# A change to a kernel

A Trainium2 kernel in Tile for eight cores. Each change is traced through the code before it is run; then its result is given, and at the end why.

## The inputs

From the reference program:

~~~python
kernel_name = 'mk_macaron_d1_jaxref_r8_86c20f'
~~~

The reference program's inputs, by name, type and shape, before any split over the cores:

~~~text
L0_attn_x: bfloat16 [4, 512, 512]
L0_attn_Wqkv: bfloat16 [512, 384]
L0_attn_bqkv: bfloat16 [384]
L0_attn_Wo: bfloat16 [128, 512]
L0_attn_bo: bfloat16 [512]
L0_ffn_router_w: bfloat16 [512, 16]
L0_ffn_router_b: bfloat16 [16]
L0_ffn_router_bias: bfloat16 [16]
L0_ffn_ew1: bfloat16 [16, 512, 128]
L0_ffn_eb1: bfloat16 [16, 128]
L0_ffn_ew2: bfloat16 [16, 512, 128]
L0_ffn_eb2: bfloat16 [16, 128]
L0_ffn_ew3: bfloat16 [16, 128, 512]
L0_ffn_eb3: bfloat16 [16, 512]
L0_ffn_sw1: bfloat16 [512, 256]
L0_ffn_sb1: bfloat16 [256]
L0_ffn_sw2: bfloat16 [512, 256]
L0_ffn_sb2: bfloat16 [256]
L0_ffn_sw3: bfloat16 [256, 512]
L0_ffn_sb3: bfloat16 [512]
~~~

## The kernel

This version passes the check below.

~~~python
import concourse.bass as bass
from concourse import mybir
from concourse.libnrt import ArmIdentity, get_dma_mask_from_physical, logical_to_physical_core_id
from concourse.masks import make_identity
BF = mybir.dt.bfloat16
F32 = mybir.dt.float32
U32 = mybir.dt.uint32
ALU = mybir.AluOpType
ACT = mybir.ActivationFunctionType
AX = mybir.AxisListType
ET = mybir.EngineType
E = 16
D = 512
NEXP = 16
def input_shard_spec():
    return {"L0_attn_x": (("core_a", "core_b"), "hbm", None)}
def kernel(tc, ins, outs):
    nc = tc.nc
    out = outs[0]
    g = {k[3:]: v for k, v in ins.items()}
    with (
        tc.sbuf_pool(name="const", bufs=1) as cp,
        tc.sbuf_pool(name="work", bufs=2) as wp,
        tc.sbuf_pool(name="big", bufs=1) as bp,
        tc.psum_pool(name="ps", bufs=2) as pp,
    ):
        x0 = bp.tile([128, 2, D], BF, name="x0")
        nc.sync.dma_start(out=x0[:], in_=g["attn_x"][0, :, :].rearrange("(p j) d -> p j d", j=2))
        rw = cp.tile([128, 4, E], BF, name="rw")
        nc.scalar.dma_start(out=rw[:], in_=g["ffn_router_w"][:, :].rearrange("(p k) e -> p k e", k=4))
        rows = cp.tile([1, 16 + 384], BF, name="rows")
        nc.scalar.dma_start(out=rows[:, 0:16], in_=g["ffn_router_b"][:].unsqueeze(0))
        nc.scalar.dma_start(out=rows[:, 16:400], in_=g["attn_bqkv"][:].unsqueeze(0))
        rbias = cp.tile([128, E], BF, name="rbias")
        nc.gpsimd.dma_start(out=rbias[:], in_=g["ffn_router_bias"][:].partition_broadcast(128))
        sw1 = cp.tile([128, 4, 256], BF, name="sw1")
        sw2 = cp.tile([128, 4, 256], BF, name="sw2")
        sw3 = cp.tile([128, 2, D], BF, name="sw3")
        nc.sync.dma_start(out=sw1[:], in_=g["ffn_sw1"][:, :].rearrange("(p k) i -> p k i", k=4))
        nc.sync.dma_start(out=sw2[:], in_=g["ffn_sw2"][:, :].rearrange("(p k) i -> p k i", k=4))
        nc.sync.dma_start(out=sw3[:], in_=g["ffn_sw3"][:, :].rearrange("(p k) i -> p k i", k=2))
        sb = cp.tile([128, 2, 2], BF, name="sb")
        nc.scalar.dma_start(out=sb[:, 0, :], in_=g["ffn_sb1"][:].rearrange("(p k) -> p k", k=2))
        nc.scalar.dma_start(out=sb[:, 1, :], in_=g["ffn_sb2"][:].rearrange("(p k) -> p k", k=2))
        eb12 = cp.tile([16, 2, 128], BF, name="eb12")
        nc.scalar.dma_start(out=eb12[:, 0, :], in_=g["ffn_eb1"][:, :])
        nc.scalar.dma_start(out=eb12[:, 1, :], in_=g["ffn_eb2"][:, :])
        b3 = cp.tile([17, D], BF, name="b3")
        nc.scalar.dma_start(out=b3[0:16, :], in_=g["ffn_eb3"][:, :])
        nc.scalar.dma_start(out=b3[16:17, :], in_=g["ffn_sb3"][:].unsqueeze(0))
        wqkv = cp.tile([128, 4, 384], BF, name="wqkv")
        nc.gpsimd.dma_start(out=wqkv[:], in_=g["attn_Wqkv"][:, :].rearrange("(p k) i -> p k i", k=4))
        wo = cp.tile([128, D], BF, name="wo")
        nc.gpsimd.dma_start(out=wo[:], in_=g["attn_Wo"][:, :])
        bo = cp.tile([128, D], BF, name="bo")
        nc.gpsimd.dma_start(out=bo[:], in_=g["attn_bo"][:].partition_broadcast(128))
        w1, w2, w3 = [], [], []
        NCH = 4
        for c in range(4):
            for nm, lst in (("ew1", w1), ("ew2", w2)):
                t = cp.tile([128, NCH, 4, 128], BF, name=f"{nm}_{c}")
                nc.sync.dma_start(out=t[:], in_=g["ffn_" + nm][c * NCH:(c + 1) * NCH, :, :].rearrange("e (p k) i -> p e k i", k=4))
                lst += [t[:, i] for i in range(NCH)]
            t = cp.tile([128, NCH, D], BF, name=f"ew3_{c}")
            nc.sync.dma_start(out=t[:], in_=g["ffn_ew3"][c * NCH:(c + 1) * NCH, :, :].rearrange("e p d -> p e d"))
            w3 += [t[:, i] for i in range(NCH)]
        ident = cp.tile([128, 128], BF, name="ident")
        make_identity(nc, ident[:])
        ones = cp.tile([128, 256], BF, name="ones")
        nc.vector.memset(ones[:], 1.0)
        mhalf = cp.tile([128, 2], F32, name="mhalf")
        nc.vector.memset(mhalf[:], -0.5)
        iota = cp.tile([128, E], F32, name="iota")
        nc.gpsimd.iota(iota[:], pattern=[[1, E]], base=0, channel_multiplier=0, allow_small_or_imprecise_dtypes=True)
        gT = cp.tile([17, 256], BF, name="gT")
        nc.vector.memset(gT[:], 1.0)
        bps = pp.tile([128, 2, E], F32, name="bps", tag="misc")
        for i in range(2):
            nc.tensor.matmul(bps[:, i, :], eb12[:, i, :], ident[0:16, 0:16], start=True, stop=True)
        b12 = cp.tile([128, 2, E], F32, name="b12")
        nc.vector.tensor_copy(b12[:], bps[:])
        qps = pp.tile([128, 2], F32, name="qps", tag="misc")
        for i in range(2):
            nc.tensor.matmul(qps[:, i:i + 1], rows[0:1, 16 + 128 * i:16 + 128 * (i + 1)], ones[0:1, 0:1], start=True, stop=True)
        qkb = cp.tile([128, 2], F32, name="qkb")
        scale = 128 ** -0.5
        nc.vector.tensor_scalar(qkb[:, 0:1], qps[:, 0:1], scale, None, ALU.mult)
        nc.vector.tensor_copy(qkb[:, 1:2], qps[:, 1:2])
        def layernorm_T(xt, nm):
            xT = wp.tile([128, 4, 256], BF, name="xT", tag="xT")
            mv = wp.tile([128, 2, 2], F32, name="mv", tag="mv")
            for j in range(2):
                st = wp.tile([128, 6], F32, name="st", tag="st")
                nc.vector.bn_stats(st[:], xt[:, j, :])
                nc.vector.bn_aggr(mv[:, j, :], st[:])
            ve = wp.tile([128, 2], F32, name="ve", tag="ve")
            nc.vector.tensor_scalar(ve[:], mv[:, :, 1], 1e-5, None, ALU.add)
            rstd = wp.tile([128, 2], F32, name="rstd", tag="rstd")
            nc.gpsimd.tensor_tensor(rstd[:], ve[:], mhalf[:], ALU.pow)
            for j in range(2):
                xn = wp.tile([128, D], BF, name="xn", tag="xn")
                nc.vector.tensor_scalar(xn[:], xt[:, j, :], mv[:, j, 0:1], rstd[:, j:j + 1], ALU.subtract, ALU.mult)
                tp = pp.tile([128, 4, 128], BF, name="tp", tag="misc")
                xv = xn[:].rearrange("t (p k) -> t k p", k=4)
                for k in range(4):
                    nc.tensor.transpose(tp[:, k, :], xv[:, k, :], ident[:])
                if j == 0:
                    nc.vector.tensor_copy(xT[:, :, j * 128:(j + 1) * 128], tp[:])
                else:
                    nc.scalar.copy(xT[:, :, j * 128:(j + 1) * 128], tp[:])
            return xT
        def ffn(xt, xT, xo):
            lp = pp.tile([128, 2, E], F32, name="lp", tag="misc")
            for j in range(2):
                for k in range(4):
                    nc.tensor.matmul(lp[:, j, :], xT[:, k, j * 128:(j + 1) * 128], rw[:, k, :], start=(k == 0), stop=False)
                nc.tensor.matmul(lp[:, j, :], ones[0:1, 0:128], rows[0:1, 0:16], start=False, stop=True)
            nmx = wp.tile([128, 2], F32, name="nmx", tag="nmx")
            nc.vector.tensor_reduce(nmx[:], lp[:], AX.X, ALU.max, negate=True)
            ex = wp.tile([128, 2, E], F32, name="ex", tag="ex")
            sm = wp.tile([128, 2], F32, name="sm", tag="sm")
            for j in range(2):
                nc.scalar.activation(ex[:, j, :], lp[:, j, :], ACT.Exp, bias=nmx[:, j:j + 1], accum_out=sm[:, j:j + 1])
            rs = wp.tile([128, 2], F32, name="rs", tag="rs")
            nc.vector.reciprocal(rs[:], sm[:])
            gate = wp.tile([128, 2, E], BF, name="gate", tag="gate")
            for j in range(2):
                sc = wp.tile([128, E], F32, name="sc", tag="sc")
                nc.vector.scalar_tensor_tensor(sc[:], ex[:, j, :], rs[:, j:j + 1], rbias[:], ALU.mult, ALU.add)
                m8 = wp.tile([128, 8], F32, name="m8", tag="m8")
                nc.vector.max(m8[:], sc[:])
                i8 = wp.tile([128, 8], U32, name="i8", tag="i8")
                nc.vector.max_index(i8[:], m8[:], sc[:])
                f2 = wp.tile([128, 2], F32, name="f2", tag="f2")
                nc.vector.tensor_copy(f2[:], i8[:, 0:2])
                eq = wp.tile([128, E], F32, name="eq", tag="eq")
                nc.vector.tensor_scalar(eq[:], iota[:], f2[:, 0:1], None, ALU.is_equal)
                mk = wp.tile([128, E], F32, name="mk", tag="mk")
                nc.vector.scalar_tensor_tensor(mk[:], iota[:], f2[:, 1:2], eq[:], ALU.is_equal, ALU.add)
                nc.vector.tensor_tensor(gate[:, j, :], mk[:], sc[:], ALU.mult)
            gp = pp.tile([16, 256], BF, name="gp", tag="misc")
            for j in range(2):
                nc.tensor.transpose(gp[:, j * 128:(j + 1) * 128], gate[:, j, :], ident[:])
            nc.vector.tensor_copy(gT[0:16, :], gp[:])
            yp = [pp.tile([128, D], F32, name=f"yp{j}", tag=f"yp{j}", bufs=1) for j in range(2)]
            units = [("s", i) for i in range(2)] + [("e", i) for i in range(NEXP)]
            for u, (kind, i) in enumerate(units):
                hp = pp.tile([128, 2, 256], F32, name="hp", tag="hp")
                for m in range(2):
                    for k in range(4):
                        if kind == "s":
                            w = (sw1, sw2)[m][:, k, :].rearrange("p (q s) -> p s q", s=2)[:, i, :]
                        else:
                            w = (w1, w2)[m][i][:, k, :]
                        nc.tensor.matmul(hp[:, m, :], w, xT[:, k, :], start=(k == 0), stop=(k == 3))
                bb = (sb[:, 0, i:i + 1], sb[:, 1, i:i + 1]) if kind == "s" else (b12[:, 0, i:i + 1], b12[:, 1, i:i + 1])
                s = wp.tile([128, 256], BF, name="s", tag="s")
                nc.scalar.activation(s[:], hp[:, 0, :], ACT.Silu, bias=bb[0])
                h = wp.tile([128, 256], BF, name="h", tag="h")
                nc.vector.scalar_tensor_tensor(h[:], hp[:, 1, :], bb[1], s[:], ALU.add, ALU.mult)
                if kind == "e":
                    gb = pp.tile([128, 256], F32, name="gb", tag="misc")
                    nc.tensor.matmul(gb[:], ident[0:16, i:i + 1].to_broadcast([16, 128]), gT[0:16, :], start=True, stop=True)
                    hg = wp.tile([128, 256], BF, name="hg", tag="hg")
                    nc.vector.tensor_tensor(hg[:], h[:], gb[:], ALU.mult)
                    h, w = hg, w3[i]
                else:
                    w = sw3[:, i, :]
                for j in range(2):
                    nc.tensor.matmul(yp[j][:], h[:, j * 128:(j + 1) * 128], w, start=(u == 0), stop=False)
            for j in range(2):
                nc.tensor.matmul(yp[j][:], gT[:, j * 128:(j + 1) * 128], b3[:], start=False, stop=True)
                nc.vector.scalar_tensor_tensor(xo[:, j, :], yp[j][:], 0.5, xt[:, j, :], ALU.mult, ALU.add)
        x1 = bp.tile([128, 2, D], F32, name="x1")
        ffn(x0, layernorm_T(x0, "a"), x1)
        xT = layernorm_T(x1, "b")
        x1b = bp.tile([128, 2, D], F32, name="x1b")
        for j in range(2):
            nc.gpsimd.tensor_tensor(x1b[:, j, :], x1[:, j, :], bo[:], ALU.add)
        qT = bp.tile([128, 256], BF, name="qT")
        kv = [bp.tile([128, 512], BF, name=f"kv{i}") for i in range(2)]
        hp = pp.tile([128, 2, 256], F32, name="hp", tag="hp")
        for m in range(2):
            for k in range(4):
                nc.tensor.matmul(hp[:, m, :], wqkv[:, k, m * 128:(m + 1) * 128], xT[:, k, :], start=(k == 0), stop=(k == 3))
        vp = pp.tile([128, 2, 128], F32, name="vp", tag="misc")
        for j in range(2):
            for k in range(4):
                nc.tensor.matmul(vp[:, j, :], xT[:, k, j * 128:(j + 1) * 128], wqkv[:, k, 256:384], start=(k == 0), stop=False)
            nc.tensor.matmul(vp[:, j, :], ones[0:1, 0:128], rows[0:1, 16 + 256:16 + 384], start=False, stop=True)
        nc.vector.tensor_scalar(kv[0][:, 0:256], hp[:, 1, :], qkb[:, 1:2], None, ALU.add)
        nc.scalar.activation(qT[:], hp[:, 0, :], ACT.Identity, bias=qkb[:, 0:1], scale=scale)
        nc.vector.tensor_copy(kv[0][:, 256:512], vp[:].rearrange("p j d -> p (j d)"))
        gath = bp.tile([128, 7, 2 * D], BF, name="gath")
        with tc.collective(replica_groups=[list(range(8))], shared_outs=[kv[1][:], gath[:]], sems=2) as cc:
            recv, recv2 = cc.sems
            for arm in tc.SwitchCoreId([ET.Pool], n=128):
                me = arm.logical % 8
                peer = logical_to_physical_core_id(arm.logical - me + (me ^ 1), 0)
                mask = get_dma_mask_from_physical(arm.pa.phys, peer)
                cc.remote_dma(kv[1][:], kv[0][:], remote_sem=recv, pid=peer % 8, routing_id=arm.pa.rid, dma_engine_mask=mask)
                cc.wait_inc(recv, bin(mask).count("1"), acquire=[kv[1][:]])
            pT = bp.tile([128, 4, 256], BF, name="pT")
            rsum = wp.tile([128, 2], F32, name="rsum", tag="rsum")
            for j in range(2):
                sp = pp.tile([128, 512], F32, name="sp", tag="hp")
                for h in range(2):
                    nc.tensor.matmul(sp[:, h * 256:(h + 1) * 256], qT[:, j * 128:(j + 1) * 128], kv[h][:, 0:256], start=True, stop=True)
                nm = wp.tile([128, 1], F32, name="nm", tag="nm")
                nc.vector.tensor_reduce(nm[:], sp[:], AX.X, ALU.max, negate=True)
                p = wp.tile([128, 512], BF, name="p", tag="p")
                nc.scalar.activation(p[:], sp[:], ACT.Exp, bias=nm[:], accum_out=rsum[:, j:j + 1])
                tp = pp.tile([128, 4, 128], BF, name="tp", tag="misc")
                for k in range(4):
                    nc.tensor.transpose(tp[:, k, :], p[:, k * 128:(k + 1) * 128], ident[:])
                nc.vector.tensor_copy(pT[:, :, j * 128:(j + 1) * 128], tp[:])
            rinv = wp.tile([128, 2], F32, name="rinv", tag="rinv")
            nc.vector.reciprocal(rinv[:], rsum[:])
            op = pp.tile([128, 256], F32, name="op", tag="misc")
            for k in range(4):
                nc.tensor.matmul(op[:], kv[k // 2][:, 256 + (k % 2) * 128:256 + (k % 2 + 1) * 128], pT[:, k, :], start=(k == 0), stop=(k == 3))
            oT = bp.tile([128, 256], BF, name="oT")
            nc.vector.tensor_copy(oT[:], op[:])
            x2 = bp.tile([128, 2, D], F32, name="x2")
            for j in range(2):
                ap = pp.tile([128, 512], F32, name="ap", tag="hp")
                nc.tensor.matmul(ap[:], oT[:, j * 128:(j + 1) * 128], wo[:], start=True, stop=True)
                nc.vector.scalar_tensor_tensor(x2[:, j, :], ap[:], rinv[:, j:j + 1], x1b[:, j, :], ALU.mult, ALU.add)
            res = bp.tile([128, 2, D], BF, name="res")
            ffn(x2, layernorm_T(x2, "c"), res)
            for arm in tc.SwitchCoreId([ET.Pool], n=128):
                me = arm.logical % 8
                base = arm.logical - me
                root = logical_to_physical_core_id(base, 0)
                if me:
                    mask = get_dma_mask_from_physical(arm.pa.phys, root)
                    cc.remote_dma(gath[:, me - 1, :], res[:].rearrange("p j d -> p (j d)"), remote_sem=recv2, pid=root % 8, routing_id=arm.pa.rid, dma_engine_mask=mask)
                else:
                    n = sum(bin(get_dma_mask_from_physical(logical_to_physical_core_id(base + r, 0), root)).count("1") for r in range(1, 8))
                    cc.wait_inc(recv2, n, acquire=[gath[:]])
        pid = nc.sync.partition_id()
        o = out[:, :, :].rearrange("b (h p j) d -> (b h) p (j d)", h=2, j=2)
        nc.sync.dma_start(out=o[0], in_=res[:].rearrange("p j d -> p (j d)"), cond=(pid == 0))
        nc.sync.dma_start(out=o[1:8].rearrange("r p f -> p r f"), in_=gath[:], cond=(pid == 0))
~~~

## The check

Each version is built for the chip and then run in the instruction-level simulator with its race detector on. The run must end, and the outputs must be finite and agree with the reference within bounds. A version can fail by a data race, a semaphore race, a deadlock, NaN or inf, wrong values, a read of memory that it has not written, or a refusal by the build. The simulator fills memory that was never written with NaN and refuses most reads of bytes that still belong to an earlier tile. Tile gives a tile its slot at its first write; tiles of one tag take their slots in the order in which the code first writes them, while other ready work may be reordered; a deadlock over slots is found when the kernel is built.

## Change 1, to the kernel above

~~~diff
--- before.py
+++ after.py
@@ -1,7 +1,8 @@
 import concourse.bass as bass
 from concourse import mybir
 from concourse.libnrt import ArmIdentity, get_dma_mask_from_physical, logical_to_physical_core_id
-from concourse.masks import make_identity
+import ml_dtypes
+import numpy as np
 BF = mybir.dt.bfloat16
 F32 = mybir.dt.float32
 U32 = mybir.dt.uint32
@@ -11,7 +12,7 @@
 ET = mybir.EngineType
 E = 16
 D = 512
-NEXP = 16
+NBASE = 3
 def input_shard_spec():
     return {"L0_attn_x": (("core_a", "core_b"), "hbm", None)}
 def kernel(tc, ins, outs):
@@ -25,6 +26,14 @@
         tc.psum_pool(name="ps", bufs=2) as pp,
     ):
         x0 = bp.tile([128, 2, D], BF, name="x0")
+        nc.scalar.preload_act_table_set("natural_log_exp_and_others")
+        cst = np.zeros((128, 144), dtype=np.float32)
+        cst[:, :128] = np.eye(128)
+        cst[:, 128:144] = np.arange(16)
+        ident = cp.tile([128, 144], BF, name="ident")
+        nc.scalar.dma_start(out=ident[:], in_=nc.inline_tensor(cst.astype(ml_dtypes.bfloat16), name="cst")[:, :])
+        iotac = cp.tile([128, 1], F32, name="iotac")
+        nc.scalar.dma_start(out=iotac[:], in_=nc.inline_tensor(np.arange(128, dtype=np.float32).reshape(128, 1), name="iotac")[:, :])
         nc.sync.dma_start(out=x0[:], in_=g["attn_x"][0, :, :].rearrange("(p j) d -> p j d", j=2))
         rw = cp.tile([128, 4, E], BF, name="rw")
         nc.scalar.dma_start(out=rw[:], in_=g["ffn_router_w"][:, :].rearrange("(p k) e -> p k e", k=4))
@@ -54,31 +63,13 @@
         nc.gpsimd.dma_start(out=wo[:], in_=g["attn_Wo"][:, :])
         bo = cp.tile([128, D], BF, name="bo")
         nc.gpsimd.dma_start(out=bo[:], in_=g["attn_bo"][:].partition_broadcast(128))
-        w1, w2, w3 = [], [], []
-        NCH = 4
-        for c in range(4):
-            for nm, lst in (("ew1", w1), ("ew2", w2)):
-                t = cp.tile([128, NCH, 4, 128], BF, name=f"{nm}_{c}")
-                nc.sync.dma_start(out=t[:], in_=g["ffn_" + nm][c * NCH:(c + 1) * NCH, :, :].rearrange("e (p k) i -> p e k i", k=4))
-                lst += [t[:, i] for i in range(NCH)]
-            t = cp.tile([128, NCH, D], BF, name=f"ew3_{c}")
-            nc.sync.dma_start(out=t[:], in_=g["ffn_ew3"][c * NCH:(c + 1) * NCH, :, :].rearrange("e p d -> p e d"))
-            w3 += [t[:, i] for i in range(NCH)]
-        ident = cp.tile([128, 128], BF, name="ident")
-        make_identity(nc, ident[:])
         ones = cp.tile([128, 256], BF, name="ones")
         nc.vector.memset(ones[:], 1.0)
-        mhalf = cp.tile([128, 2], F32, name="mhalf")
-        nc.vector.memset(mhalf[:], -0.5)
-        iota = cp.tile([128, E], F32, name="iota")
-        nc.gpsimd.iota(iota[:], pattern=[[1, E]], base=0, channel_multiplier=0, allow_small_or_imprecise_dtypes=True)
         gT = cp.tile([17, 256], BF, name="gT")
         nc.vector.memset(gT[:], 1.0)
-        bps = pp.tile([128, 2, E], F32, name="bps", tag="misc")
-        for i in range(2):
-            nc.tensor.matmul(bps[:, i, :], eb12[:, i, :], ident[0:16, 0:16], start=True, stop=True)
-        b12 = cp.tile([128, 2, E], F32, name="b12")
-        nc.vector.tensor_copy(b12[:], bps[:])
+        w1 = [cp.tile([128, 4, 128], BF, name=f"w1_{s}") for s in range(E)]
+        w2 = [cp.tile([128, 4, 128], BF, name=f"w2_{s}") for s in range(E)]
+        w3 = [cp.tile([128, D], BF, name=f"w3_{s}") for s in range(E)]
         qps = pp.tile([128, 2], F32, name="qps", tag="misc")
         for i in range(2):
             nc.tensor.matmul(qps[:, i:i + 1], rows[0:1, 16 + 128 * i:16 + 128 * (i + 1)], ones[0:1, 0:1], start=True, stop=True)
@@ -86,6 +77,8 @@
         scale = 128 ** -0.5
         nc.vector.tensor_scalar(qkb[:, 0:1], qps[:, 0:1], scale, None, ALU.mult)
         nc.vector.tensor_copy(qkb[:, 1:2], qps[:, 1:2])
+        eps = cp.tile([128, 1], F32, name="eps")
+        nc.vector.memset(eps[:], 1e-5)
         def layernorm_T(xt, nm):
             xT = wp.tile([128, 4, 256], BF, name="xT", tag="xT")
             mv = wp.tile([128, 2, 2], F32, name="mv", tag="mv")
@@ -93,17 +86,16 @@
                 st = wp.tile([128, 6], F32, name="st", tag="st")
                 nc.vector.bn_stats(st[:], xt[:, j, :])
                 nc.vector.bn_aggr(mv[:, j, :], st[:])
-            ve = wp.tile([128, 2], F32, name="ve", tag="ve")
-            nc.vector.tensor_scalar(ve[:], mv[:, :, 1], 1e-5, None, ALU.add)
             rstd = wp.tile([128, 2], F32, name="rstd", tag="rstd")
-            nc.gpsimd.tensor_tensor(rstd[:], ve[:], mhalf[:], ALU.pow)
+            nc.scalar.activation(rstd[:], mv[:, :, 1], ACT.Ln, bias=eps[:])
+            nc.scalar.activation(rstd[:], rstd[:], ACT.Exp, scale=-0.5)
             for j in range(2):
                 xn = wp.tile([128, D], BF, name="xn", tag="xn")
                 nc.vector.tensor_scalar(xn[:], xt[:, j, :], mv[:, j, 0:1], rstd[:, j:j + 1], ALU.subtract, ALU.mult)
                 tp = pp.tile([128, 4, 128], BF, name="tp", tag="misc")
                 xv = xn[:].rearrange("t (p k) -> t k p", k=4)
                 for k in range(4):
-                    nc.tensor.transpose(tp[:, k, :], xv[:, k, :], ident[:])
+                    nc.tensor.transpose(tp[:, k, :], xv[:, k, :], ident[:, 0:128])
                 if j == 0:
                     nc.vector.tensor_copy(xT[:, :, j * 128:(j + 1) * 128], tp[:])
                 else:
@@ -123,7 +115,10 @@
                 nc.scalar.activation(ex[:, j, :], lp[:, j, :], ACT.Exp, bias=nmx[:, j:j + 1], accum_out=sm[:, j:j + 1])
             rs = wp.tile([128, 2], F32, name="rs", tag="rs")
             nc.vector.reciprocal(rs[:], sm[:])
+            nc.scalar.preload_act_table(ACT.Silu)
             gate = wp.tile([128, 2, E], BF, name="gate", tag="gate")
+            mk = wp.tile([128, 2, E], BF, name="mk", tag="mk")
+            iota = ident[:, 128:144]
             for j in range(2):
                 sc = wp.tile([128, E], F32, name="sc", tag="sc")
                 nc.vector.scalar_tensor_tensor(sc[:], ex[:, j, :], rs[:, j:j + 1], rbias[:], ALU.mult, ALU.add)
@@ -133,19 +128,48 @@
                 nc.vector.max_index(i8[:], m8[:], sc[:])
                 f2 = wp.tile([128, 2], F32, name="f2", tag="f2")
                 nc.vector.tensor_copy(f2[:], i8[:, 0:2])
-                eq = wp.tile([128, E], F32, name="eq", tag="eq")
-                nc.vector.tensor_scalar(eq[:], iota[:], f2[:, 0:1], None, ALU.is_equal)
-                mk = wp.tile([128, E], F32, name="mk", tag="mk")
-                nc.vector.scalar_tensor_tensor(mk[:], iota[:], f2[:, 1:2], eq[:], ALU.is_equal, ALU.add)
-                nc.vector.tensor_tensor(gate[:, j, :], mk[:], sc[:], ALU.mult)
+                eq = wp.tile([128, E], BF, name="eq", tag="eq")
+                nc.vector.tensor_scalar(eq[:], iota, f2[:, 0:1], None, ALU.is_equal)
+                nc.vector.scalar_tensor_tensor(mk[:, j, :], iota, f2[:, 1:2], eq[:], ALU.is_equal, ALU.add)
+                nc.vector.tensor_tensor(gate[:, j, :], mk[:, j, :], sc[:], ALU.mult)
+            cp_ = pp.tile([128, E], F32, name="cp_", tag="misc")
+            for j in range(2):
+                nc.tensor.matmul(cp_[:], ones[:, 0:128], mk[:, j, :], start=(j == 0), stop=(j == 1))
+            cnt = wp.tile([128, E], F32, name="cnt", tag="cnt")
+            nc.vector.tensor_copy(cnt[:], cp_[:])
+            c8 = wp.tile([128, 8], F32, name="c8", tag="c8")
+            nc.vector.max(c8[:], cnt[:])
+            ctl = wp.tile([128, 16], U32, name="ctl", tag="ctl")
+            nc.vector.max_index(ctl[:, 0:8], c8[:], cnt[:])
+            nc.vector.tensor_copy(ctl[:, 8:16], c8[:])
+            def load_weights(c, n, s0):
+                _, regs = nc.values_load_multi_w_load_instructions(c[0:1, 0:n], engines=[ET.SP, ET.Pool], min_val=0, max_val=E - 1,
+                                                                   skip_runtime_bounds_check_because="indices into a row of 16")
+                return regs
+            def fetch(e, s):
+                nc.sync.dma_start(out=w1[s][:], in_=g["ffn_ew1"][bass.ds(e, 1), :, :].rearrange("e (p k) i -> p (e k) i", k=4))
+                nc.sync.dma_start(out=w2[s][:], in_=g["ffn_ew2"][bass.ds(e, 1), :, :].rearrange("e (p k) i -> p (e k) i", k=4))
+                nc.gpsimd.dma_start(out=w3[s][:], in_=g["ffn_ew3"][bass.ds(e, 1), :, :].rearrange("e p d -> p (e d)"))
+            reg = load_weights(ctl, 8, 0)
+            for s_ in range(NBASE):
+                fetch(reg[s_], s_)
             gp = pp.tile([16, 256], BF, name="gp", tag="misc")
             for j in range(2):
-                nc.tensor.transpose(gp[:, j * 128:(j + 1) * 128], gate[:, j, :], ident[:])
-            nc.vector.tensor_copy(gT[0:16, :], gp[:])
+                nc.tensor.transpose(gp[:, j * 128:(j + 1) * 128], gate[:, j, :], ident[:, 0:128])
+            nc.scalar.copy(gT[0:16, :], gp[:])
+            def slot_tables(c, nm):
+                oh = wp.tile([16, 8], BF, name="oh" + nm, tag="oh" + nm)
+                nc.vector.tensor_scalar(oh[:], c[0:16, 0:8], iotac[0:16, :], None, ALU.is_equal)
+                bps = pp.tile([128, 2, 8], F32, name="bps", tag="misc")
+                for i in range(2):
+                    nc.tensor.matmul(bps[:, i, :], eb12[:, i, :], oh[:], start=True, stop=True)
+                b12 = wp.tile([128, 2, 8], F32, name="b12" + nm, tag="b12" + nm)
+                nc.vector.tensor_copy(b12[:], bps[:])
+                return oh, b12
+            tabs = [slot_tables(ctl, "a"), None]
             yp = [pp.tile([128, D], F32, name=f"yp{j}", tag=f"yp{j}", bufs=1) for j in range(2)]
-            units = [("s", i) for i in range(2)] + [("e", i) for i in range(NEXP)]
-            for u, (kind, i) in enumerate(units):
-                hp = pp.tile([128, 2, 256], F32, name="hp", tag="hp")
+            def hidden(kind, i):
+                hp = pp.tile([128, 2, 256], F32, name="hp", tag="hp", bufs=3)
                 for m in range(2):
                     for k in range(4):
                         if kind == "s":
@@ -153,21 +177,57 @@
                         else:
                             w = (w1, w2)[m][i][:, k, :]
                         nc.tensor.matmul(hp[:, m, :], w, xT[:, k, :], start=(k == 0), stop=(k == 3))
-                bb = (sb[:, 0, i:i + 1], sb[:, 1, i:i + 1]) if kind == "s" else (b12[:, 0, i:i + 1], b12[:, 1, i:i + 1])
+                if kind == "s":
+                    bb = (sb[:, 0, i:i + 1], sb[:, 1, i:i + 1])
+                else:
+                    oh, b12 = tabs[i // 8]
+                    bb = (b12[:, 0, i % 8:i % 8 + 1], b12[:, 1, i % 8:i % 8 + 1])
                 s = wp.tile([128, 256], BF, name="s", tag="s")
                 nc.scalar.activation(s[:], hp[:, 0, :], ACT.Silu, bias=bb[0])
-                h = wp.tile([128, 256], BF, name="h", tag="h")
+                h = wp.tile([128, 256], BF, name="h", tag="h", bufs=3)
                 nc.vector.scalar_tensor_tensor(h[:], hp[:, 1, :], bb[1], s[:], ALU.add, ALU.mult)
-                if kind == "e":
-                    gb = pp.tile([128, 256], F32, name="gb", tag="misc")
-                    nc.tensor.matmul(gb[:], ident[0:16, i:i + 1].to_broadcast([16, 128]), gT[0:16, :], start=True, stop=True)
-                    hg = wp.tile([128, 256], BF, name="hg", tag="hg")
-                    nc.vector.tensor_tensor(hg[:], h[:], gb[:], ALU.mult)
-                    h, w = hg, w3[i]
+                if kind == "s":
+                    return h, sw3[:, i, :]
+                gb = pp.tile([128, 256], F32, name="gb", tag="misc")
+                nc.tensor.matmul(gb[:], oh[:, i % 8:i % 8 + 1].to_broadcast([16, 128]), gT[0:16, :], start=True, stop=True)
+                hg = wp.tile([128, 256], BF, name="hg", tag="hg", bufs=3)
+                nc.vector.tensor_tensor(hg[:], h[:], gb[:], ALU.mult)
+                return hg, w3[i][:]
+            def project(hw, first=False):
+                h, w = hw
+                for j in range(2):
+                    nc.tensor.matmul(yp[j][:], h[:, j * 128:(j + 1) * 128], w, start=first, stop=False)
+            project(hidden("s", 0), True)
+            project(hidden("s", 1))
+            for s_ in range(NBASE):
+                project(hidden("e", s_))
+            cond = nc.values_load_multi_w_load_instructions(ctl[0:1, 8:16], min_val=0, max_val=256,
+                                                            skip_runtime_bounds_check_because="token counts")[1]
+            def more(s0):
+                if s0 == 6:
+                    blk = [6, 7]
+                elif s0 == 8:
+                    blk = list(range(8, 16))
                 else:
-                    w = sw3[:, i, :]
-                for j in range(2):
-                    nc.tensor.matmul(yp[j][:], h[:, j * 128:(j + 1) * 128], w, start=(u == 0), stop=False)
+                    blk = [s0]
+                with tc.If(cond[min(s0, 7)] > 0):
+                    rg = reg
+                    if s0 == 8:
+                        cn2 = wp.tile([128, E], F32, name="cn2", tag="cn2")
+                        nc.vector.match_replace(cn2[:], c8[:], cnt[:], -1.0)
+                        d8 = wp.tile([128, 8], F32, name="d8", tag="d8")
+                        nc.vector.max(d8[:], cn2[:])
+                        ctl2 = wp.tile([128, 8], U32, name="ctl2", tag="ctl2")
+                        nc.vector.max_index(ctl2[:], d8[:], cn2[:])
+                        rg = load_weights(ctl2, 8, 8)
+                        tabs[1] = slot_tables(ctl2, "b")
+                    for s_ in blk:
+                        fetch(rg[s_ % 8], s_)
+                    for s_ in blk:
+                        project(hidden("e", s_))
+                    if blk[-1] < 15:
+                        more(blk[-1] + 1)
+            more(NBASE)
             for j in range(2):
                 nc.tensor.matmul(yp[j][:], gT[:, j * 128:(j + 1) * 128], b3[:], start=False, stop=True)
                 nc.vector.scalar_tensor_tensor(xo[:, j, :], yp[j][:], 0.5, xt[:, j, :], ALU.mult, ALU.add)
@@ -212,7 +272,7 @@
                 nc.scalar.activation(p[:], sp[:], ACT.Exp, bias=nm[:], accum_out=rsum[:, j:j + 1])
                 tp = pp.tile([128, 4, 128], BF, name="tp", tag="misc")
                 for k in range(4):
-                    nc.tensor.transpose(tp[:, k, :], p[:, k * 128:(k + 1) * 128], ident[:])
+                    nc.tensor.transpose(tp[:, k, :], p[:, k * 128:(k + 1) * 128], ident[:, 0:128])
                 nc.vector.tensor_copy(pT[:, :, j * 128:(j + 1) * 128], tp[:])
             rinv = wp.tile([128, 2], F32, name="rinv", tag="rinv")
             nc.vector.reciprocal(rinv[:], rsum[:])
~~~

### Trace

1. The diff, in order.
- Imports: `make_identity` goes; numpy and `ml_dtypes` come; `NEXP` becomes `NBASE = 3`.
- `ident` becomes [128,144] BF, filled by DMA from an inline tensor; new `iotac` [128,1] F32 by DMA; an activation table set is preloaded.
- The all-expert loads, `mhalf`, `iota` and the global `b12` go; 48 slot tiles `w1_s`, `w2_s`, `w3_s` come.
- New `eps`; `rstd` is made by Ln then Exp instead of a Pool power.
- Transposes take `ident[:, 0:128]`.
- Router: `mk` becomes [128,2,16] BF; new `cp_` (tag misc), `cnt`, `c8`, `ctl`; register loads; `fetch` by index.
- `slot_tables` gives `oh` and `b12`; the `gT` copy moves to ScalarE.
- `hidden` and `project` replace the unit loop; `hp`, `h`, `hg` have `bufs=3`.
- Nested `tc.If` blocks cover slots 3 to 15.
- The attention transpose takes `ident[:, 0:128]`.

2. Who writes the constants? `cst[:, :128] = np.eye(128)` and `cst[:, 128:144] = np.arange(16)` go to `ident` by one DMA. Values 0 to 15 are exact in bf16. The transposes in `layernorm_T`, the `gate` transpose and the attention transpose all read columns 0:128, a 128 by 128 identity. No remaining use takes `ident[:]` in a matmul, and the old `iota[:]` reads became `iota`, a slice. Both new constants have a writer before their first read.

3. Is a removed name still read? `mhalf`, `ve` and `make_identity` have no later use. `b12` is now unpacked from `tabs[i // 8]`, and the old `ident[0:16, i:i + 1]` selector became `oh[:, i % 8:i % 8 + 1]`. `NEXP` and `units` are gone with their loop. Nothing dangles.

4. Layernorm. `ACT.Ln` with `bias=eps[:]` gives ln(var + 1e-5); `ACT.Exp, scale=-0.5` gives (var + 1e-5)^-0.5, the old power. `eps` is memset before the function is called. The in-place second activation is a same-tile dependence that Tile synchronises. The Trainium skill's page on ScalarE says one named set holds both exp and ln, and that the back end places a load before an activation that needs one, so a preload of Silu cannot leave Exp with the wrong table.

5. Counts. `mk` holds 0 or 1 per expert, since the two top indices differ. `ones[:, 0:128]` against `mk[:, j, :]`, with start at j=0 and stop at j=1, puts the column sum over 256 tokens on every partition. At most 256, exact in F32. So `cnt` is the same on all partitions, and `ctl[0:1, ...]` and `ctl[0:16, 0:8]` agree.

6. Are equal counts given distinct slots? `nc.vector.max(c8[:], cnt[:])` then `max_index` on 16 values will often meet ties, zeros above all. If ties returned one index, a busy expert could be counted twice and another lost. The Trainium skill pairs a match-value load with an index find of eight, but does not say how ties resolve. The code relies on successive occurrences, and `match_replace` at slot 8 relies on the same. This stays a residual risk for wrong values.

7. The If chain by hand. `more(3)`: `blk=[3]`, tests `cond[3]`. Then 4 and 5 likewise. `more(6)`: `blk=[6,7]`, tests `cond[6]`; if only slot 6 is used, slot 7 has count 0 and its gate row is zero, adding zero. `more(8)`: tests `cond[min(8,7)]`, that is `cond[7]`; if slot 7 is empty, no later slot can be used. Counts descend, so nesting skips only empty experts. Last block 8 to 15: `rg[s_ % 8]` gives 0 to 7, `tabs[1]` is set just before, and `blk[-1]` = 15 ends recursion.

8. The second eight. `match_replace(cn2, c8, cnt, -1.0)` leaves eight values of at least 0 beside eight of -1, so `d8` picks the remaining eight experts, given step 6. Their loads, biases and gate selectors all come from `ctl2`. Consistent.

9. Slot tables. `oh` compares U32 indices converted to fp32 with the partition number: [16,8], one-hot per slot. `eb12[:, i, :]` (16 by 128) against `oh` gives [128,8]. `gb` broadcasts the selected `gT` row to 128 partitions. The start matmuls in `bps` use disjoint columns and do not accumulate, so a cleared bit does no harm. Shapes hold.

10. PSUM. misc 2 banks, `hp` 3, `yp0` and `yp1` 1 each: 7 of 8. Tag `hp` is also used with the pool's default 2 at `name="sp"` and `name="ap"`; whether a mixed count is accepted does not appear in the code. Even two slots suffice, because each `hp` is consumed in its own `hidden`.

11. Accumulation of `yp` over Ifs. `project(hidden("s", 0), True)` starts both banks; all later calls have start False, and the final `b3` matmul stops. No other tile shares those banks, so a skipped block leaves the partial sum intact.

12. Slot deadlock? In misc the order in `ffn` is `lp`, `cp_`, `gp`, `bps`, then `gb` per expert unit, with a second `bps` before those of slots 8 to 15; each is copied or read at once and needs nothing that comes later in misc. `yp` is released after `xo`, before the second `ffn`. `hp` and the expert units' `h` are drained in `hidden`, the shared units' `h` and `hg` by `project`. No cycle appears.

13. Fetch. `w1[s]` is filled by SP, `w3[s]` by Pool; `load_weights` names both engines, so both hold the registers. `"e (p k) i -> p (e k) i"` merges a size-1 dim, leaving 4 by 128 with k contiguous in the row. Index 15 is the last legal expert. The second `ffn` rewrites slots after the first's matmuls; Tile tracks that WAR. A slot skipped is neither written nor read.

14. Registers. Per `ffn`, SP and Pool hold 8 indices, 8 counts, and 8 more in the deepest block. The register limit is not in the code. SBUF weights remain 48 KiB per partition, so space needs no sum.

15. Weighing. No certain fault was found. The riskiest new access is the slot selection by `max_index` over tied counts, with `match_replace` following the same rule; next come build acceptance of mixed `bufs` and the register load. The line that closes the conditional reads is `project(hidden("e", s_))` standing in the same If as `fetch(rg[s_ % 8], s_)`. The forecast is a pass.

Verdict before the run: it passes the check (chance of passing: 69 in 100).

### Result

The version was refused by the build.

~~~text
AssertionError: In a pool, same tags must have the same bufs, align_bytes and offset, but bufs 2 != 3 or align_bytes 32 != 32 or offset None != None for hp
~~~

## Trying a fix

Step 10 raised this, leaving acceptance open. The 3 belongs to tag `hp` in `hidden`, traced first; the 2 is the pool default, met at the attention's own `hp`, which the step omits, then at `sp` and `ap`. All three need `bufs=3`, which keeps the change's third buffer.

~~~diff
--- before.py
+++ after.py
@@ -240,5 +240,5 @@
         qT = bp.tile([128, 256], BF, name="qT")
         kv = [bp.tile([128, 512], BF, name=f"kv{i}") for i in range(2)]
-        hp = pp.tile([128, 2, 256], F32, name="hp", tag="hp")
+        hp = pp.tile([128, 2, 256], F32, name="hp", tag="hp", bufs=3)
         for m in range(2):
             for k in range(4):
@@ -264,5 +264,5 @@
             rsum = wp.tile([128, 2], F32, name="rsum", tag="rsum")
             for j in range(2):
-                sp = pp.tile([128, 512], F32, name="sp", tag="hp")
+                sp = pp.tile([128, 512], F32, name="sp", tag="hp", bufs=3)
                 for h in range(2):
                     nc.tensor.matmul(sp[:, h * 256:(h + 1) * 256], qT[:, j * 128:(j + 1) * 128], kv[h][:, 0:256], start=True, stop=True)
@@ -284,5 +284,5 @@
             x2 = bp.tile([128, 2, D], F32, name="x2")
             for j in range(2):
-                ap = pp.tile([128, 512], F32, name="ap", tag="hp")
+                ap = pp.tile([128, 512], F32, name="ap", tag="hp", bufs=3)
                 nc.tensor.matmul(ap[:], oT[:, j * 128:(j + 1) * 128], wo[:], start=True, stop=True)
                 nc.vector.scalar_tensor_tensor(x2[:, j, :], ap[:], rinv[:, j:j + 1], x1b[:, j, :], ALU.mult, ALU.add)
~~~

All four calls of tag `hp` now give 3. Each tile is 2 KiB per partition, one bank, so PSUM holds 2 for `misc`, 3 for `hp` and 2 for `yp0` and `yp1`: 7 of 8. The tags `h` and `hg` have one call each. The early refusal may hide a later fault: the register count of the nested If blocks, slots first written inside them, or tied counts in `max_index`. A pass is more likely than not. Chance of passing: 73 in 100.

The patched version passed the check.

The run confirms that one count for all four tiles of tag `hp` lets the build through, and that nothing hidden behind the refusal fails the check; the patched version was not run on a chip. The patch cures the fault and gives up no part of the change. The run does not settle tied counts in `max_index` for other inputs, nor prove that each added `bufs=3` is needed, since none was tried alone.

## Why change 1 failed

Within a pool, one tag names one set of slots, so every tile of that tag must give the same `bufs`; a tile without `bufs` takes the default of `tc.psum_pool(name="ps", bufs=2)`. Before the change no tile of this tag gave `bufs`, so all of them inherited that one default and agreed.

On a chip. The build refuses this version, so no program exists and nothing reaches a chip.

The trace in hindsight. Step 10 reached the place and let it go. It closed with "Even two slots suffice", which answers whether the slots are enough, not whether one tag may have two counts. Two numbers for one set of slots contradict each other. Step 15 then ranked this build question behind tie handling in `max_index`.

Step 14 gives the counts to SP and Pool alone, but the `cond` load has no `engines=` argument, so the printed line does not support that limit. The tie risk of step 6 is not what the message reports, and the patched version passes with those lines untouched. The bank sum of 7 and the 48 KiB of weights recount correctly.

To carry over. When a change adds a tile to a tag, or adds or alters `bufs`, `align_bytes` or `offset` on one tile, list every tile of that tag in the same pool, including those that inherit the pool's default, and require one value of each for all.
